# A change to a kernel

A Trainium2 kernel in raw Bass. Each change is traced through the code before it is run; then its result is given, and at the end why.

## The inputs

From the reference program:

~~~python
kernel_name = 'mk_metaformer_d2_conv_nhwc128_r2_41f5a6'
~~~

The reference program's inputs, by name, type and shape:

~~~text
x: float32 [1, 256, 256, 64]
L0_conv_mask: float32 [1, 256, 256]
L0_conv_ln_in_w: float32 [64]
L0_conv_ln_in_b: float32 [64]
L0_conv_w_ap: float32 [64, 64]
L0_conv_b_ap: float32 [64]
L0_conv_w_ag: float32 [64, 64]
L0_conv_b_ag: float32 [64]
L0_conv_w_bp: float32 [64, 64]
L0_conv_b_bp: float32 [64]
L0_conv_w_bg: float32 [64, 64]
L0_conv_b_bg: float32 [64]
L0_conv_ln_out_w: float32 [64]
L0_conv_ln_out_b: float32 [64]
L0_conv_w_z: float32 [64, 64]
L0_conv_b_z: float32 [64]
L0_conv_w_g: float32 [64, 64]
L0_conv_b_g: float32 [64]
L0_ffn_W: float32 [64, 64]
L0_ffn_V: float32 [64, 64]
L0_ffn_gamma: float32 [64]
L0_ffn_beta: float32 [64]
L1_conv_mask: float32 [1, 256, 256]
L1_conv_w_ap: float32 [64, 64]
L1_conv_b_ap: float32 [64]
L1_conv_w_ag: float32 [64, 64]
L1_conv_b_ag: float32 [64]
L1_conv_w_bp: float32 [64, 64]
L1_conv_b_bp: float32 [64]
L1_conv_w_bg: float32 [64, 64]
L1_conv_b_bg: float32 [64]
L1_conv_w_g: float32 [64, 64]
L1_conv_b_g: float32 [64]
L1_conv_w_z: float32 [64, 64]
L1_conv_b_z: float32 [64]
L1_conv_ln_in_w: float32 [64]
L1_conv_ln_in_b: float32 [64]
L1_conv_ln_out_w: float32 [64]
L1_conv_ln_out_b: float32 [64]
L1_ffn_router_w: float32 [64, 8]
L1_ffn_router_b: float32 [8]
L1_ffn_expert_w: float32 [8, 64, 64]
L1_ffn_expert_b: float32 [8, 64]
~~~

## The kernel

This version passes the check below. Parts that the changes do not touch are left out, as marked.

~~~python
from contextlib import ExitStack
import numpy as np
import concourse.bass as bass
from concourse import mybir
F32 = mybir.dt.float32
BF16 = mybir.dt.bfloat16
I32 = mybir.dt.int32
ALU = mybir.AluOpType
ACT = mybir.ActivationFunctionType
AX = mybir.AxisListType
P = 128
N = 256
C = 64
H = 2
R = 4
G = N // R
BLK = 32
NB = N // BLK
RB = NB // H
CH = 2
YROWS = 2 * R
YB = N // YROWS
E = 8
class Scope(ExitStack):
# ... lines 25 to 27 left out
    def sb(self, name, shape, dt=F32):
        return self.enter_context(self.nc.sbuf_tensor(f"{self.tag}_{name}", shape, dt))
    def ps(self, name, shape=(P, 512), dt=F32):
        return self.enter_context(self.nc.psum_tensor(f"{self.tag}_{name}", list(shape), dt))
    def sem(self, name):
        self.sems.append(self.nc.alloc_semaphore(f"{self.tag}_{name}"))
        return self.sems[-1]
# ... lines 35 to 39 left out
def over(ap, n):
    return ap.unsqueeze(len(ap.shape)).to_broadcast(list(ap.shape) + [n])
def constants(nc, ident, ones3, numbers):
    with Scope(nc, "cst") as m:
        made, rows_made = m.sem("made"), m.sem("rows_made")
        with nc.Block() as block:
            @block.vector
            def _(dve):
                dve.memset(ones3[:], 0.0).then_inc(rows_made, 1)
                dve.wait_ge(rows_made, 1)
                for q in range(3):
                    dve.memset(ones3[32 * q:32 * q + 1, :], 1.0).then_inc(rows_made, 1)
            @block.gpsimd
            def _(pool):
                pool.memset(ident[:], 0.0).then_inc(made, 1)
                pool.memset(numbers[:, 0:1], -0.5).then_inc(made, 1)
                pool.memset(numbers[:, 1:2], 1.0).then_inc(made, 1)
                pool.memset(numbers[:, 2:3], 1.5).then_inc(made, 1)
                pool.wait_ge(made, 4)
                pool.affine_select(out=ident[:], in_=ident[:], compare_op=ALU.not_equal, fill=1.0, base=0,
                                   pattern=[[-1, P]], channel_multiplier=1).then_inc(made, 1)
def center_weights(nc, tag, weights, ident, banks, biases=None):
    with Scope(nc, tag) as m:
        center = m.sb("center", [P, P])
        deal = m.sb("deal", [P, P]) if biases else None
        pc = banks
        step, centered = m.sem("step"), m.sem("centered")
        cuts = [(w, bias, at, min(at + 512, w.shape[1])) for w, bias in zip(weights, biases or weights)
                for at in range(0, w.shape[1], 512)]
        with nc.Block() as block:
            @block.vector
            def _(dve):
                if biases:
                    dve.memset(deal[:], 0.0)
                dve.memset(center[:], 0.0).then_inc(step, 1)
                dve.wait_ge(step, 1)
                for h in range(H):
                    if biases:
                        dve.memset(deal[32 * h:32 * h + 1, h * C:(h + 1) * C], 1.0 / C)
                    ins = dve.memset(center[h * C:(h + 1) * C, h * C:(h + 1) * C], -1.0 / C)
                ins.then_inc(step, 1)
                dve.wait_ge(step, 2)
                dve.tensor_tensor(center[:], center[:], ident[:], ALU.add).then_inc(step, 1)
                for n, (w, bias, a, b) in enumerate(cuts):
                    dve.wait_ge(centered, n + 1)
                    dve.tensor_copy(w[:, a:b], pc[n % 2][:, 0:b - a]).then_inc(step, 1)
            @block.tensor
            def _(pe):
                for n, (w, bias, a, b) in enumerate(cuts):
                    pe.wait_ge(step, 3 + max(n - 1, 0))
                    ins = pe.matmul(pc[n % 2][:, 0:b - a], center[:], w[:, a:b], start=True, stop=not biases)
# ... lines 91 to 167 stand in the diff
    scale, eps = kind
    stats = [m.sb(f"ln_stats{q}", [P, tiles // 2, 2, 3]) for q in range(2)]
    var = [m.sb(f"ln_var{q}", [P, tiles]) for q in range(2)]
    rstd = [m.sb(f"ln_rstd{q}", [P, tiles]) for q in range(2)]
    counted, var_made, known, scaled = (m.sem(n) for n in ("ln_counted", "ln_var_made", "ln_known", "ln_scaled"))
    def take_stats(dve, q, pairs, first):
        for k, pair in enumerate(pairs):
            ins = dve.bn_stats(stats[q][:, first + k].rearrange("p t s -> p (t s)"), pair.rearrange("p t c -> p c t"))
        if first + len(pairs) == tiles // 2:
            ins.then_inc(counted, 1)
    def finish_variances(dve, n, q):
        dve.wait_ge(counted, n + 1)
        dve.tensor_scalar(var[q][:].rearrange("p (k t) -> p k t", t=2), stats[q][:, :, :, 2], scale / C, eps,
                          ALU.mult, ALU.add).then_inc(var_made, 1)
    def find_variances(dve, n, q, pairs):
        take_stats(dve, q, pairs, 0)
        finish_variances(dve, n, q)
    def find_scales(pool, n, q):
        pool.wait_ge(var_made, n + 1)
        pool.tensor_tensor(rstd[q][:], var[q][:], numbers[:, 0:1].to_broadcast([P, tiles]), ALU.pow
                           ).then_inc(scaled if shifts else known, 1)
        if shifts:
            pool.wait_ge(scaled, n + 1)
            pool.tensor_tensor(shifts[q][:].rearrange("p (k t) -> p k t", t=2), stats[q][:, :, :, 1],
                               rstd[q][:].rearrange("p (k t) -> p k t", t=2), ALU.mult).then_inc(known, 1)
# ... lines 193 to 201 left out
        self.turn, self.base, self.looped, self.body = turn, base, looped, body
# ... lines 203 to 216 left out
def unit_steps(eng, step, first, last, head, tail, body=8):
# ... lines 218 to 225 left out
def fold_weights(nc, tag, packed, cols, weight, bank):
    with Scope(nc, tag) as m:
        pack = m.sb("pack", [P, P + 2 + cols])
        fold = m.sb("fold", [P, P])
        loaded, made, folded = m.sem("loaded"), m.sem("made"), m.sem("folded")
        with nc.Block() as block:
            @block.sync
            def _(sp):
                sp.dma_start(pack[:], packed).then_inc(loaded, 16)
            @block.vector
            def _(dve):
                dve.wait_ge(loaded, 16)
                dve.tensor_scalar(fold[:], pack[:, 0:P], pack[:, P:P + 1], pack[:, P + 1:P + 2], ALU.mult, ALU.add
                                  ).then_inc(made, 1)
                dve.wait_ge(folded, 1)
                dve.tensor_scalar(weight, bank[:, 0:cols], 1.0 / C, None, ALU.mult).then_inc(made, 1)
            @block.tensor
            def _(pe):
                pe.wait_ge(made, 1)
                pe.matmul(bank[:, 0:cols], fold[:], pack[:, P + 2:], start=True, stop=True).then_inc(folded, 1)
MAGIC = 0x5f3759df - (1 << 22) - (1 << 31)
def conv_project(nc, tag, x, mask, packed, a_res, b_dram, gate_dram, ident, numbers, parts=None):
    KINDS = 5
    COLS = KINDS * C
    HALF = P // 2
    CHUNKS = C // CH
    PIECES = 4
    PIECE = CHUNKS // PIECES
    PER = BLK // R
    B_STORED = 16 * H * PIECES
    T = H * R
    SCALE, EPS = DOUBLE
    with Scope(nc, tag) as m:
        weight = m.sb("weight", [P, COLS])
        tp = m.ps("tp")
# ... lines 261 to 268 left out
        stats = [m.sb(f"stats{q}", [P, 4, T, 3]) for q in range(2)]
        half_var = [m.sb(f"half_var{q}", [P, 4, T]) for q in range(2)]
        shifted = m.sb("shifted", [P, 4 * T], I32)
        guess = m.sb("guess", [P, 4 * T], I32)
        root = m.sb("root", [P, 4, T])
        rstd = [m.sb(f"rstd{q}", [P, 4, T]) for q in range(2)]
# ... lines 275 to 278 left out
        x_in = [m.sem(f"x_in{q}") for q in range(8)]
# ... lines 280 to 282 left out
        y_in, y_turned, summed = m.sem("y_in"), m.sem("y_turned"), m.sem("summed")
        counted, guessed, refined, scaled = (m.sem(n) for n in ("counted", "guessed", "refined", "scaled"))
        xn_act, xn_pool, xt_made, zt_made = (m.sem(n) for n in ("xn_act", "xn_pool", "xt_made", "zt_made"))
        v_made, sig_made, prod_made, masked, seen = (
            m.sem(n) for n in ("v_made", "sig_made", "prod_made", "masked", "seen"))
        REFINES = 14
        FIRST, LAST = -10, G + 4
# ... lines 290 to 294 left out
        def slot(u, i):
            return (u.n * R + i) % 3
        with nc.Block() as block:
# ... lines 298 to 478 left out
            def _(act):
                def normalise(u, part):
# ... lines 481 to 487 left out
                    for i in range(part * R // 2, (part + 1) * R // 2):
                        ins = act.activation(xn[u.mod(2)][:, i, 0, :], xs[u.mod(8)][:, 0, i, :], ACT.Identity,
                                             scale=rstd[q][:, k, i * H:i * H + 1], bias=lift[q][:, k, i * H:i * H + 1])
# ... lines 491 to 519 left out
            def _(pe):
                def turn_y(u):
# ... lines 522 to 525 left out
                    if (u - 1).real:
                        pe.wait_ge(summed, u.n)
# ... lines 528 to 530 left out
                def flip(u):
# ... lines 532 to 541 left out
                def project(u, i):
                    if not u.real:
                        return
                    if i == 0:
                        pe.wait_ge(zt_made, u.n + 1)
                        pe.sem_inc(seen, 1)
                    row = u.n * R + i
                    if row >= 3:
                        pe.wait_ge(prod_made, row - 2)
                        pe.sem_inc(seen, 1)
                    for h in range(H):
                        half = slice(h * HALF, (h + 1) * HALF)
                        pe.matmul(pv[slot(u, i)][:, h, 0:COLS], zt[u.mod(2)][half, i * P:(i + 1) * P], weight[half, :],
                                  start=True, stop=True).then_inc(v_made, 1)
                def step(s):
                    project(s, 0)
                    turn_y(s + 8)
                    project(s, 1)
                    flip(s + 1)
# ... lines 561 to 754 stand in the diff
        average = m.sb("average", [P, P])
        gamma_col, beta_col = m.sb("gamma", [P, 1]), m.sb("beta", [P, 1])
        xs = [m.sb(f"x{q}", [P, H, R, C]) for q in range(4)]
        xn = [m.sb(f"xn{q}", [P, R, H, C]) for q in range(2)]
        zt = [m.sb(f"zt{q}", [P, R * P]) for q in range(2)]
        find_variances, find_scales, rstd, known, (take_stats, finish_variances) = layer_norm(m, H * R, PLAIN, numbers)
        batch = m.sb("batch", [P, G, 6])
        moments = m.sb("moments", [P, 2])
        means, diff, var = m.sb("means", [P, 1]), m.sb("diff", [P, 1]), m.sb("var", [P, 1])
        inv = m.sb("inv", [P, 1])
        tp = [m.ps(f"tp{q}") for q in range(2)]
        po = [m.ps(f"po{q}") for q in range(2)]
        pm = m.ps("pm")
        pm2 = m.ps("pm2")
        x_in = [m.sem(f"x_in{q}") for q in range(4)]
        w_in, zeroed, w_made = m.sem("w_in"), m.sem("zeroed"), m.sem("w_made")
        xn_made, xt_made, zt_made, o_made, wx_made, counted = (
            m.sem(n) for n in ("xn_made", "xt_made", "zt_made", "o_made", "wx_made", "counted"))
        end = m.sem("end")
        inv_made = m.sem("inv_made")
        averaged = m.sem("averaged")
        with nc.Block() as block:
            @block.sync
            def _(sp):
                sp.wait_ge(zeroed, 1)
                for h in range(H):
                    sp.dma_start(weight[h * C:(h + 1) * C, h * C:(h + 1) * C], w_t).then_inc(w_in, 16)
                    sp.dma_start(gamma_col[h * C:(h + 1) * C, :], gamma.unsqueeze(1)).then_inc(w_in, 16)
                    sp.dma_start(beta_col[h * C:(h + 1) * C, :], beta.unsqueeze(1)).then_inc(w_in, 16)
                sp.wait_ge(w_in, 16 * 3 * H)
            @block.vector
            def _(dve):
                dve.memset(weight[:], 0.0).then_inc(zeroed, 1)
        center_weights(nc, tag + "c", [weight[:]], ident, po)
        with nc.Block() as block:
            @block.sync
            def _(sp):
                sp.sem_inc(xn_made, 4)
                with sp.Fori(0, G // 4) as t:
                    for j in range(4):
                        n = t * 4 + j
                        sp.wait_ge(xn_made, n + 1)
                        sp.dma_start(xs[j][:], x[:, :, bass.ds(n * R, R), :]).then_inc(x_in[j], 16)
            @block.vector
            def _(dve):
                at = 0
                for a in range(H):
                    for b in range(H):
                        cols = average[:, a * C:(a + 1) * C]
# ... lines 804 to 810 left out
                def measure(n, t, j):
                    dve.wait_ge(x_in[j], 16 * (t + 1))
                    take_stats(dve, j % 2, [xs[j][:, h, i:i + 2, :] for h in range(H) for i in range(0, R, 2)], 0)
# ... lines 814 to 818 left out
                def count(u):
# ... lines 820 to 855 left out
            def _(pool):
                find_scales(pool, 0, 0)
                find_scales(pool, 1, 1)
                find_scales(pool, 2, 0)
                def unit(u, t, j, ahead):
                    if ahead > 2:
                        find_scales(pool, u + 3, (j + 3) % 2)
                quads(pool, unit)
                pool.wait_ge(end, 2 * H + 6)
                pool.tensor_tensor(inv[:], inv[:], numbers[:, 0:1], ALU.pow).then_inc(inv_made, 1)
            @block.tensor
            def _(pe):
                def flip(n, q):
                    pe.wait_ge(xn_made, n + 5)
                    for i in range(R):
                        ins = pe.transpose(tp[q][:, i * P:(i + 1) * P], xn[q][:, i].rearrange("p h c -> p (h c)"),
                                           ident[:])
                    ins.then_inc(xt_made, 1)
# ... lines 874 to 902 left out
def scan(nc, tag, v_t, wx, scale, shift, y_dram):
    STEPS = 64
    SH = P // STEPS
    CHUNKS = N * H * SH
    WARM = 16
    NY = 8
# ... lines 909 to 921 left out
        pc = m.ps("count")
        v_in, zeroed, started, product, summed, y_made, ends_made, check, counted, again_made = (
            m.sem(n) for n in ("v_in", "zeroed", "started", "product", "summed", "y_made", "ends_made", "check",
                               "counted", "again_made"))
        seen = m.sem("seen")
        CHECKS = 5
        stored = [m.sem(f"stored{q}") for q in range(2)]
# ... lines 929 to 940 left out
        def sweeps(eng, run, sets_flag=False):
# ... lines 942 to 1063 left out
def experts(nc, tag, x, packed, selector, out, ident, numbers):
    T = H * R
    EP = E // 2
    F16 = mybir.dt.float16
    HALF = P // 2
    with Scope(nc, tag) as m:
        pack = m.sb("pack", list(packed.shape))
        cut = {}
        at = 0
        for name, width in EXPERT_PACK:
# ... lines 1074 to 1079 left out
        rest = [m.sb(f"rest{q}", [P, H, R, C]) for q in range(4)]
# ... lines 1081 to 1085 left out
        stats = [m.sb(f"stats{q}", [P, T, 3]) for q in range(2)]
        var = [m.sb(f"var{q}", [P, T]) for q in range(2)]
        rstd = [m.sb(f"rstd{q}", [P, T]) for q in range(2)]
# ... lines 1089 to 1091 left out
        below = m.sb("below", [P, T4, E])
        first = m.sb("first", [P, T4, E])
# ... lines 1094 to 1102 left out
        tp = m.ps("tp")
        rt = m.ps("routing")
        po = m.ps("po")
        tb = m.ps("tb")
        pb = [m.ps(f"spread{q}") for q in range(4)]
        loaded, folded, weights_made = (m.sem(n) for n in ("loaded", "folded", "weights_made"))
        with nc.Block() as block:
            @block.sync
            def _(sp):
                sp.dma_start(pack[:], packed).then_inc(loaded, 16)
                sp.dma_start(select[:].rearrange("p h e c -> p (h e c)"), selector).then_inc(loaded, 16)
            @block.tensor
            def _(pe):
                pe.wait_ge(loaded, 32)
                pe.matmul(pb[0][:, 0:EP * C], cut["center"], cut["expert"], start=True, stop=False)
                pe.matmul(pb[0][:, 0:EP * C], cut["deal"], cut["expert_bias"], start=False, stop=True)
                pe.matmul(pb[1][:, 0:H * E], cut["center"], cut["router"], start=True, stop=False)
                pe.matmul(pb[1][:, 0:H * E], cut["deal"], cut["router_bias"], start=False, stop=True
                          ).then_inc(folded, 1)
            @block.vector
            def _(dve):
                dve.wait_ge(folded, 1)
                dve.tensor_copy(expert[:].rearrange("p e c -> p (e c)"), pb[0][:, 0:EP * C]).then_inc(weights_made, 1)
                dve.tensor_copy(router[:], pb[1][:, 0:H * E]).then_inc(weights_made, 1)
        x_in = [m.sem(f"x_in{q}") for q in range(4)]
        rest_in = [m.sem(f"rest_in{q}") for q in range(4)]
        stored = [m.sem(f"stored{q}") for q in range(4)]
        doubled = [m.sem(f"doubled{q}") for q in range(8)]
        counted, var_made, scaled, multiplied, known, xn_made, xt_made, zt_made, l_made, l_copied = (
            m.sem(n) for n in ("counted", "var_made", "scaled", "multiplied", "known", "xn_made", "xt_made", "zt_made", "l_made", "l_copied"))
# ... lines 1133 to 1136 left out
        e_made, y_copied, y_turned, out_made, seen = (
            m.sem(n) for n in ("e_made", "y_copied", "y_turned", "out_made", "seen"))
        RANK_STEPS, WEIGH_STEPS = 8, 6
        DVE_BLOCKS = 8
        FIRST, LAST, HEAD, TAIL = -12, G + 1, 14, 16
# ... lines 1142 to 1147 left out
        with nc.Block() as block:
# ... lines 1149 to 1389 left out
                def store(u):
                    if not u.real:
                        return
                    act.wait_ge(out_made, u.n + 1)
                    act.dma_start(out[:, :, row_block(u), :], rest[u.mod(4)][:]).then_inc(stored[u.mod(4)], 16)
# ... lines 1395 to 1409 left out
            def _(pe):
# ... lines 1411 to 1441 left out
                def spread_out(u, p):
# ... lines 1443 to 1450 left out
                    rows = wt16[(u.base // 4) % 2][:, u.mod(4) * P:(u.mod(4) + 1) * P]
# ... lines 1452 to 1497 left out
EXPERT_PACK = [("center", P), ("deal", P), ("expert", E // 2 * C), ("router", H * E), ("expert_bias", E // 2 * C),
               ("router_bias", H * E), ("rank", E), ("lower", 1), ("far", 1)]
def pack_experts(router_w, router_b, expert_w, expert_b):
    eye = np.eye(H, dtype=np.float32)
    ones = np.ones((C, C), np.float32)
    part = {
# ... lines 1504 to 1518 left out
    packed = np.concatenate([part[name] for name, _ in EXPERT_PACK], 1)
    row = np.arange(P)
    pick_h, pick_e = row % 16 // E, row % E
    h, e, half = np.arange(H)[:, None, None], 2 * np.arange(E // 2)[None, :, None], (np.arange(P) // C)[None, None, :]
    selector = (pick_h[:, None, None, None] == h) & (pick_e[:, None, None, None] == e + half)
    return packed, selector.reshape(P, -1).astype(np.float16)
def pack_conv(w):
    names = ("ag", "bg", "g", "ap", "bp")
    packed = np.zeros((P, P + 2 + 5 * C), np.float32)
    packed[0:C, 0:P] = np.tile(C * np.eye(C, dtype=np.float32) - 1.0, (1, 2))
    packed[0:C, P] = w["ln_in_w"]
    packed[0:C, P + 1] = w["ln_in_b"]
    packed[C, P + 1] = 1.0
# ... lines 1532 to 1539 stand in the diff
    b_dram = scratch("b_scratch", [H, C // CH, P, H, RB, BLK, CH])
    gate_dram = scratch("gate_scratch", [P, H, N, C])
    t0 = scratch("after_conv0", [P, H, N, C])
    y_dram = scratch("scan_scratch", [P, YB, P, YROWS])
    t1 = scratch("after_scan", [P, H, N, C])
    t2 = scratch("after_conv1", [P, H, N, C])
    with ExitStack() as s:
        ident = s.enter_context(nc.sbuf_tensor("ident", [P, P], F32))
        ones3 = s.enter_context(nc.sbuf_tensor("ones3", [P, P], BF16))
# ... lines 1549 to 1559 stand in the diff
                    scan_input(nc, "si", t0, a["L0_ffn_W_t"], a["L0_ffn_gamma"], a["L0_ffn_beta"], wx, scale, shift,
                               ident, numbers)
                    scan(nc, "sc", a["L0_ffn_V_t"], wx, scale, shift, y_dram)
        experts(nc, "ex", t2, a["expert_pack"], a["expert_select"], out, ident, numbers)
def kernel(**inputs):
    import concourse.bacc as bacc
    from concourse.bass_utils import run_bass_kernel_spmd
    arrays = {}
    for name, value in inputs.items():
        v = np.asarray(value)
        if name == "x":
            v = v.reshape(N, H, P, C).transpose(2, 1, 0, 3)
        elif name.endswith("_mask"):
# ... lines 1573 to 1581 stand in the diff
    nc = bacc.Bacc("TRN2", target_bir_lowering=False, num_devices=1)
    aps = {k: nc.dram_tensor("in_" + k, v.shape, mybir.dt.from_np(v.dtype), kind="ExternalInput").ap()
           for k, v in arrays.items()}
    out = nc.dram_tensor("out_0", (P, H, N, C), F32, kind="ExternalOutput").ap()
    build(nc, aps, out)
    r = run_bass_kernel_spmd(nc, [{"in_" + k: v for k, v in arrays.items()}], core_ids=[0])
    return r.results[0]["out_0"].transpose(2, 1, 0, 3).reshape(1, N, N, C)
~~~

## The check

Each version is built for the chip and then run in the instruction-level simulator with its race detector on. The run must end, and the outputs must be finite and agree with the reference within bounds. A version can fail by a data race, a semaphore race, a deadlock, NaN or inf, wrong values, a read of memory that it has not written, or a refusal by the build. The simulator fills memory that was never written with NaN and refuses most reads of bytes that still belong to an earlier tile.

## Change 1, to the kernel above

~~~diff
--- before.py
+++ after.py
@@ -91,77 +91,6 @@
                     if biases:
                         ins = pe.matmul(pc[n % 2][:, 0:b - a], deal[:], bias[:, a:b], start=False, stop=True)
                     ins.then_inc(centered, 1)
-def prepare_weights(nc, tag, weight, bias3, blocks, gain, offset, ident):
-    width = len(blocks) * H * C
-    with Scope(nc, tag) as m:
-        gain_col = m.sb("gain_col", [P, 1])
-        offset_col = m.sb("offset_col", [P, 1])
-        offset_rows = m.sb("offset_rows", [P, P])
-        bias_rows = m.sb("bias_rows", [P, width])
-        part = [m.sb(f"part{q}", [P, width], BF16) for q in range(3 if bias3 is not None else 0)]
-        folded = [m.ps(f"folded{q}") for q in range(2)]
-        zeroed, loaded, rows, summed, step = (m.sem(n) for n in ("zeroed", "loaded", "rows", "summed", "step"))
-        n_loads = len(blocks) * (H + 1) + 2 * H
-        cuts = [(at, min(at + 512, width)) for at in range(0, width, 512)]
-        with nc.Block() as block:
-            @block.sync
-            def _(sp):
-                sp.wait_ge(zeroed, 3)
-                for k, (matrix, bias) in enumerate(blocks):
-                    for h in range(H):
-                        at = (k * H + h) * C
-                        sp.dma_start(weight[h * C:(h + 1) * C, at:at + C], matrix).then_inc(loaded, 16)
-                    at = k * H * C
-                    sp.dma_start(bias_rows[0:65:32, at:at + H * C].rearrange("q (h c) -> q h c", h=H),
-                                 bias.unsqueeze(0).unsqueeze(0).to_broadcast([3, H, C])).then_inc(loaded, 16)
-                for h in range(H):
-                    sp.dma_start(gain_col[h * C:(h + 1) * C, :], gain.unsqueeze(1)).then_inc(loaded, 16)
-                    sp.dma_start(offset_col[h * C:(h + 1) * C, :], offset.unsqueeze(1)).then_inc(loaded, 16)
-            @block.tensor
-            def _(pe):
-                pe.wait_ge(rows, 1)
-                for q, (a, b) in enumerate(cuts):
-                    pe.matmul(folded[q][:, 0:b - a], offset_rows[:], weight[:, a:b],
-                              start=True, stop=True).then_inc(summed, 1)
-            @block.vector
-            def _(dve):
-                dve.memset(weight[:], 0.0).then_inc(zeroed, 1)
-                dve.memset(bias_rows[:], 0.0).then_inc(zeroed, 1)
-                dve.memset(offset_rows[:], 0.0).then_inc(zeroed, 1)
-                if bias3 is not None:
-                    dve.memset(bias3[:], 0.0).then_inc(step, 1)
-                dve.wait_ge(loaded, 16 * n_loads)
-                dve.wait_ge(zeroed, 3)
-                for q in range(3):
-                    ins = dve.tensor_copy(offset_rows[:, 32 * q:32 * q + 1], offset_col[:])
-                ins.then_inc(rows, 1)
-                dve.wait_ge(summed, len(cuts))
-                for q, (a, b) in enumerate(cuts):
-                    ins = dve.tensor_tensor(bias_rows[:, a:b], bias_rows[:, a:b], folded[q][:, 0:b - a], ALU.add)
-                ins.then_inc(step, 1)
-                dve.tensor_scalar(weight[:], weight[:], gain_col[:], None, ALU.mult).then_inc(step, 1)
-                if bias3 is None:
-                    dve.wait_ge(step, 2)
-                    columns = bias_rows[:].rearrange("p (k h c) -> p k h c", h=H, c=C)
-                    for h in range(H):
-                        dve.memset(columns[32 * h:32 * h + 1, :, 1 - h, :], 0.0)
-                    return
-                at = 3
-                dve.wait_ge(step, at)
-                for q in range(3):
-                    dve.tensor_copy(part[q][:], bias_rows[:]).then_inc(step, 1)
-                    at += 1
-                    dve.wait_ge(step, at)
-                    if q < 2:
-                        dve.tensor_tensor(bias_rows[:], bias_rows[:], part[q][:], ALU.subtract).then_inc(step, 1)
-                        at += 1
-                        dve.wait_ge(step, at)
-                cols = bias3.shape[1]
-                for q in range(3):
-                    ins = dve.tensor_copy(bias3[32 * q:32 * q + 32, :], part[q][32 * q:32 * q + 32, 0:cols])
-                ins.then_inc(step, 1)
-        center_weights(nc, tag + "c", [weight[:]], ident, folded,
-                       [bias_rows[:]] if bias3 is None else None)
 PLAIN = (1.0, 1e-5)
 DOUBLE = (1.0 + 1e-5, 1e-11)
 def layer_norm(m, tiles, kind, numbers, shifts=None):
@@ -561,194 +490,284 @@
                     project(s, 2)
                     project(s, 3)
                 run(pe, step)
-def conv_combine(nc, tag, x, w, a_res, b_dram, gate_dram, out, ident, ones3, numbers):
-    TI = P
-    TILES = [(h, ih) for h in range(H) for ih in range(N // TI)]
-    STEPS = 16
-    SR = TI // STEPS
-    SC = C // STEPS
-    SUBS = SC // CH
-    BUFS = 3
-    TURN = 2 * BUFS
+def newton(pool, numbers, guess, half_var, root, rstd, done, base):
+    three_halves = numbers[:, 2:3].to_broadcast(list(rstd.shape))
+    for k in range(3):
+        was = guess if k == 0 else rstd
+        for j, (out, a, b, op) in enumerate([(root, was, was, ALU.mult), (root, root, half_var, ALU.mult),
+                                             (root, root, three_halves, ALU.subtract), (rstd, was, root, ALU.mult)]):
+            if j or k:
+                pool.wait_ge(done, base + 4 * k + j)
+            pool.tensor_tensor(out, a, b, op).then_inc(done, 1)
+def conv_combine(nc, tag, x, packed, a_res, b_dram, gate_dram, out, ident, ones3, numbers):
+    CHUNKS = C // CH
+    SR = 8
+    STEPS = N // SR
     PAIRS = SR // 2
-    ROUNDS = len(TILES) + 1
-    last_step = len(TILES) * STEPS - 1
+    QUAD = 4 * SR
+    LAST = H * STEPS
+    ROOTS = 12
+    LEAD = 6
+    SAFE = STEPS - 4
     rows = [t.rearrange("p h i c -> p (h i) c") for t in (x, gate_dram, out)]
     with Scope(nc, tag) as m:
         weight = m.sb("weight", [P, H * C])
         bias3 = m.sb("bias3", [P, C], BF16)
-        prepare_weights(nc, tag + "p", weight, bias3, [(w["w_z"], w["b_z"])], w["ln_out_w"], w["ln_out_b"], ident)
-        ptile = [m.sb(f"p{q}", [P, TI, C]) for q in range(2)]
-        bch = [m.sb(f"bch{q}", [P, H, P, CH]) for q in range(BUFS)]
-        gs = [m.sb(f"g{q}", [P, SR, C]) for q in range(2)]
-        pn = m.sb("pn", [P, SR, C])
-        pt = m.sb("pt", [P, PAIRS * P])
-        find_variances, find_scales, rstd, known, _ = layer_norm(m, SR, PLAIN, numbers)
-        psum = [m.ps(f"sum{q}") for q in range(2)]
+        po = [m.ps(f"po{q}") for q in range(2)]
+        fold_projection(nc, tag + "w", packed, weight, bias3, po)
+        ptile = m.sb("p", [P, N, C])
+        room = [m.sb(f"room{q}", [P, 512]) for q in range(6)]
+        stats = m.sb("stats", [P, 4, SR, 3])
+        half_var = m.sb("half_var", [P, QUAD])
+        shifted = m.sb("shifted", [P, QUAD], I32)
+        guess = m.sb("guess", [P, QUAD], I32)
+        root = m.sb("root", [P, QUAD])
+        rstd = [m.sb(f"rstd{q}", [P, 4, SR]) for q in range(2)]
+        psum = [m.ps(f"sum{q}") for q in range(3)]
         tp = [m.ps(f"tp{q}") for q in range(2)]
-        po = [m.ps(f"po{q}") for q in range(2)]
-        b_in = [m.sem(f"b_in{j}") for j in range(BUFS)]
+        gs = room[4:6]
+        b_in = [m.sem(f"b_in{q}") for q in range(6)]
+        x_in = [m.sem(f"x_in{q}") for q in range(4)]
+        g_in = [m.sem(f"g_in{q}") for q in range(2)]
         chunk_used, p_made = m.sem("chunk_used"), m.sem("p_made")
-        x_in = [m.sem(f"x_in{q}") for q in range(2)]
-        g_in = [m.sem(f"g_in{q}") for q in range(2)]
-        pn_made, pt_made, pt_copied, o_made, gated, added, stored = (
-            m.sem(n) for n in ("pn_made", "pt_made", "pt_copied", "o_made", "gated", "added", "stored"))
-        def rounds(eng, body):
-            for r in range(ROUNDS):
-                for q in range(2):
-                    body(r, 0, q, q == 0, False, (0, (r * STEPS + q) * SUBS))
-                with eng.Fori(0, (STEPS - 4) // TURN) as turn:
-                    for k in range(TURN):
-                        body(r, turn * BUFS + (1 + k // 2), k % 2, False, False, (turn, (r * STEPS + 2 + k) * SUBS))
-                for q in range(2):
-                    body(r, STEPS // 2 - 1, q, False, q == 1, (0, ((r + 1) * STEPS - 2 + q) * SUBS))
-        def chunk(at, j):
-            turn, number = at
-            return (number + j) % BUFS, turn * (TURN * SUBS // BUFS) + (number + j) // BUFS
-        def now(part, r, t, q):
-            if r > 0:
-                half = t + (r - 1) * (STEPS // 2)
-                part(half * 2 + q, half, q, r - 1)
-        def behind(part, r, t, q, first):
-            if r > 0 and not (r == 1 and first):
-                half = t + (r - 1) * (STEPS // 2) - (1 - q)
-                part(half * 2 + 1 - q, half, 1 - q, r - 2 if first else r - 1)
-        def before(part, r, t, q, last):
-            if r == 1 and isinstance(t, int) and t == 0 and q == 0:
-                part(0, 0, 0, 0)
-            if r > 0 and not (r == ROUNDS - 1 and last):
-                half = t + (r - 1) * (STEPS // 2) + q
-                part(half * 2 + 1 - q, half, 1 - q, r if last else r - 1)
-        def at_end(part):
-            part(last_step, last_step // 2, 1, len(TILES) - 1)
-        def slot(n, tile, i=None):
-            at = (n - tile * STEPS) * SR
-            return bass.ds(at, SR) if i is None else bass.ds(at + i, 2)
+        counted, guessed, refined = m.sem("counted"), m.sem("guessed"), m.sem("refined")
+        pn_made, flipped, pt_copied, o_made, gated, added = (
+            m.sem(n) for n in ("pn_made", "flipped", "pt_copied", "o_made", "gated", "added"))
+        stored_early, stored_late, stored, seen = (
+            m.sem(n) for n in ("stored_early", "stored_late", "stored", "seen"))
+        def buffer(k):
+            if k < CHUNKS:
+                return k % 6, k // 6, k - 6
+            t = k - CHUNKS
+            q = t % 2
+            first_half = len(range(q, CHUNKS, 6))
+            return q, first_half + t // 2, k - 2 if t >= 2 else max(range(q, CHUNKS, 6))
+        def pn(n):
+            return room[2 if n < STEPS or n % 2 == 0 else 0][:].rearrange("p (i c) -> p i c", c=C)
+        def pt(n):
+            return room[3 if n < STEPS or n % 2 == 0 else 1]
+        def spare(n):
+            return 1 if n <= STEPS else 2
+        def p_rows(n, i, count):
+            at = n % STEPS * SR + i
+            if n < STEPS:
+                return ptile[:, at:at + count, :]
+            return a_res[:, 0, :, at:at + count].rearrange("p c i -> p i c")
+        def x_rows(n):
+            return ptile[:, n % STEPS * SR:(n % STEPS + 1) * SR, :]
         with nc.Block() as block:
             @block.sync
             def _(sp):
-                sp.sem_inc(chunk_used, BUFS)
-                def body(r, t, q, first, last, at):
-                    if r < len(TILES):
-                        for j in range(SUBS):
-                            s = t * 2 + q
-                            buf, _ = chunk(at, j)
-                            sp.wait_ge(chunk_used, (s + r * STEPS) * SUBS + j + 1)
-                            sp.dma_start(bch[buf][:].rearrange("p k j c -> p (k j c)"),
-                                         b_dram[TILES[r][0], bass.ds(s * SUBS + j, 1)]
-                                         .rearrange("n p k b j c -> p (n k b j c)")).then_inc(b_in[buf], 16)
-                rounds(sp, body)
+                def load_b(k):
+                    q, _, last = buffer(k)
+                    if last >= 0:
+                        sp.wait_ge(chunk_used, last + 1)
+                    sp.dma_start(room[q][:], b_dram[k // CHUNKS, k % CHUNKS].rearrange("p k b j c -> p (k b j c)")
+                                 ).then_inc(b_in[q], 16)
+                def load_x(n):
+                    if n < STEPS:
+                        sp.wait_ge(pn_made, n + 1)
+                    elif n % STEPS < SAFE:
+                        sp.wait_ge(stored_early, 16 * SAFE)
+                    else:
+                        sp.wait_ge(stored_late, 16 * (STEPS - SAFE))
+                    if n >= 4:
+                        sp.sem_inc(seen, 1)
+                        sp.wait_ge(added, n - 3)
+                        sp.sem_inc(seen, 1)
+                    sp.dma_start(x_rows(n), rows[0][:, n * SR:(n + 1) * SR, :]).then_inc(x_in[n % 4], 16)
+                for k in range(CHUNKS + 2):
+                    load_b(k)
+                for n in range(STEPS):
+                    load_x(n)
+                    if n + 2 < CHUNKS:
+                        load_b(CHUNKS + n + 2)
+                for n in range(STEPS, LAST):
+                    load_x(n)
             @block.tensor
             def _(pe):
-                pe.sem_inc(pt_made, 1)
-                def add_up(r, s, q, chunks):
-                    _, ih = TILES[r]
-                    n = s + r * STEPS
-                    pe.wait_ge(p_made, n + 1)
-                    for j in range(SUBS):
-                        buf, before_it = chunk(chunks, j)
-                        pe.wait_ge(b_in[buf], (before_it + 1) * 16)
-                        for c in range(CH):
-                            at = (j * CH + c) * TI
-                            for k in range(H):
-                                ins = pe.matmul(psum[q][:, at:at + TI], bch[buf][:, k, :, c],
-                                                a_res[:, k, bass.ds(s * SC + j * CH + c, 1), ih * TI:(ih + 1) * TI],
-                                                start=k == 0, stop=k == H - 1)
-                        ins.then_inc(chunk_used, 1)
-                def flip(n, half, q, tile):
+                def add_up(k):
+                    q, before_it, _ = buffer(k)
+                    b = room[q][:].rearrange("p (k j c) -> p k j c", k=H, c=CH)
+                    pe.wait_ge(b_in[q], (before_it + 1) * 16)
+                    if k >= 3:
+                        pe.wait_ge(p_made, k - 2)
+                    for c in range(CH):
+                        for half in range(H):
+                            ins = pe.matmul(psum[k % 3][:, c * N:(c + 1) * N], b[:, half, :, c],
+                                            a_res[:, half, k % CHUNKS * CH + c, :], start=half == 0, stop=half == H - 1)
+                    ins.then_inc(chunk_used, 1)
+                def flip(n):
                     pe.wait_ge(pn_made, n + 1)
+                    if n >= 2:
+                        pe.wait_ge(pt_copied, n - 1)
                     for j in range(PAIRS):
-                        ins = pe.transpose(tp[q][:, j * P:(j + 1) * P],
-                                           pn[:, 2 * j:2 * j + 2, :].rearrange("p i c -> p (i c)"), ident[:])
-                    ins.then_inc(pt_made, 1)
-                def project(n, half, q, tile):
+                        ins = pe.transpose(tp[n % 2][:, j * P:(j + 1) * P],
+                                           pn(n)[:, 2 * j:2 * j + 2, :].rearrange("p i c -> p (i c)"), ident[:])
+                    ins.then_inc(flipped, 1)
+                def project(n):
                     pe.wait_ge(pt_copied, n + 1)
-                    pe.wait_ge(gated, n + 1)
-                    pe.matmul(po[q][:], ones3[:], bias3[:].unsqueeze(1).to_broadcast([P, SR, C]),
+                    if n >= 2:
+                        pe.wait_ge(gated, n - 1)
+                    pe.matmul(po[n % 2][:], ones3[:], bias3[:].unsqueeze(1).to_broadcast([P, SR, C]),
                               start=True, stop=True)
                     for j in range(PAIRS):
-                        ins = pe.matmul(po[q][:, j * 2 * C:(j + 1) * 2 * C], pt[:, j * P:(j + 1) * P], weight[:],
+                        ins = pe.matmul(po[n % 2][:, j * 2 * C:(j + 1) * 2 * C], pt(n)[:, j * P:(j + 1) * P], weight[:],
                                         start=False, stop=True, skip_group_check=True)
                     ins.then_inc(o_made, 1)
-                def body(r, t, q, first, last, at):
-                    if r < len(TILES):
-                        add_up(r, t * 2 + q, q, at)
-                    behind(project, r, t, q, first)
-                    now(flip, r, t, q)
-                rounds(pe, body)
-                at_end(project)
+                for k in range(CHUNKS):
+                    add_up(k)
+                for n in range(STEPS):
+                    add_up(CHUNKS + n)
+                    if n:
+                        project(n - 1)
+                    flip(n)
+                project(STEPS - 1)
+                for n in range(STEPS, LAST):
+                    flip(n)
+                    if n > STEPS:
+                        project(n - 1)
+                project(LAST - 1)
             @block.vector
             def _(dve):
-                dve.sem_inc(gated, 2)
-                def measure(n, half, q, tile):
-                    dve.wait_ge(p_made, (tile + 1) * STEPS + 2)
-                    find_variances(dve, n, q, [ptile[tile % 2][:, slot(n, tile, i), :] for i in range(0, SR, 2)])
-                def scale(n, half, q, tile):
-                    dve.wait_ge(known, n + 1)
-                    dve.wait_ge(pt_made, n + 1)
-                    dve.tensor_tensor(pn[:], ptile[tile % 2][:, slot(n, tile), :], over(rstd[q][:], C),
-                                      ALU.mult).then_inc(pn_made, 1)
-                def gate(n, half, q, tile):
+                def measure(n):
+                    dve.wait_ge(p_made, CHUNKS if n < STEPS else 2 * CHUNKS)
+                    if n % 4 == 0 and n:
+                        dve.wait_ge(guessed, n // 4 * 3 - 2)
+                    for i in range(0, SR, 2):
+                        ins = dve.bn_stats(stats[:, n % 4, i:i + 2, :].rearrange("p t s -> p (t s)"),
+                                           p_rows(n, i, 2).rearrange("p t c -> p c t"))
+                    ins.then_inc(counted, 1)
+                    if n % 4 == 3:
+                        first_guess(n // 4)
+                def first_guess(quad):
+                    dve.wait_ge(counted, quad * 4 + 4)
+                    if quad:
+                        dve.wait_ge(refined, quad * ROOTS)
+                    dve.tensor_scalar(half_var[:], stats[:, :, :, 2].rearrange("p n i -> p (n i)"), 0.5 / C, 0.5e-5,
+                                      ALU.mult, ALU.add).then_inc(guessed, 1)
+                    dve.wait_ge(guessed, quad * 3 + 1)
+                    dve.tensor_scalar(shifted[:], half_var[:].bitcast(I32), 1, None, ALU.logical_shift_right
+                                      ).then_inc(guessed, 1)
+                    dve.wait_ge(guessed, quad * 3 + 2)
+                    dve.tensor_scalar(guess[:], shifted[:], -1, MAGIC, ALU.mult, ALU.add).then_inc(guessed, 1)
+                def scale(n):
+                    dve.wait_ge(refined, (n // 4 + 1) * ROOTS)
+                    if n:
+                        dve.wait_ge(flipped, n + 1 - spare(n))
+                    else:
+                        dve.wait_ge(chunk_used, CHUNKS)
+                    dve.tensor_tensor(pn(n), p_rows(n, 0, SR), over(rstd[n // 4 % 2][:, n % 4, :], C), ALU.mult
+                                      ).then_inc(pn_made, 1)
+                def gate(n):
                     dve.wait_ge(o_made, n + 1)
-                    dve.wait_ge(g_in[q], (half + 1) * 16)
-                    flat = gs[q][:].rearrange("p i c -> p (i c)")
-                    dve.tensor_tensor(flat, po[q][:], flat, ALU.mult).then_inc(gated, 1)
-                def body(r, t, q, first, last, at):
-                    before(measure, r, t, q, last)
-                    now(scale, r, t, q)
-                    behind(gate, r, t, q, first)
-                rounds(dve, body)
-                at_end(gate)
+                    dve.wait_ge(g_in[n % 2], (n // 2 + 1) * 16)
+                    dve.tensor_tensor(gs[n % 2][:], po[n % 2][:], gs[n % 2][:], ALU.mult).then_inc(gated, 1)
+                for half in range(H):
+                    for n in range(half * STEPS, half * STEPS + LEAD):
+                        measure(n)
+                    for n in range(half * STEPS, (half + 1) * STEPS):
+                        scale(n)
+                        if n + LEAD < (half + 1) * STEPS:
+                            measure(n + LEAD)
+                        if n % STEPS:
+                            gate(n - 1)
+                    gate(n)
             @block.gpsimd
             def _(pool):
-                def rescaling(n, half, q, tile):
-                    find_scales(pool, n, q)
-                def add(n, half, q, tile):
-                    pool.wait_ge(gated, n + 3)
-                    pool.wait_ge(x_in[q], (half + 1) * 16)
-                    at = ptile[tile % 2][:, slot(n, tile), :]
-                    pool.tensor_tensor(at, at, gs[q][:], ALU.add).then_inc(added, 1)
-                def body(r, t, q, first, last, at):
-                    before(rescaling, r, t, q, last)
-                    behind(add, r, t, q, first)
-                rounds(pool, body)
-                at_end(add)
+                def refine(quad):
+                    pool.wait_ge(guessed, quad * 3 + 3)
+                    if quad >= 2:
+                        pool.wait_ge(pn_made, (quad - 1) * 4)
+                    newton(pool, numbers, guess[:].bitcast(F32), half_var[:], root[:],
+                           rstd[quad % 2][:].rearrange("p n i -> p (n i)"), refined, quad * ROOTS)
+                def add(n):
+                    pool.wait_ge(gated, n + 1)
+                    pool.wait_ge(x_in[n % 4], (n // 4 + 1) * 16)
+                    pool.tensor_tensor(x_rows(n), x_rows(n), gs[n % 2][:].rearrange("p (i c) -> p i c", c=C), ALU.add
+                                       ).then_inc(added, 1)
+                for half in range(H):
+                    refine(half * STEPS // 4)
+                    for n in range(half * STEPS, (half + 1) * STEPS):
+                        if n % 4 == 2 and n + 4 < (half + 1) * STEPS:
+                            refine(n // 4 + 1)
+                        if n % STEPS:
+                            add(n - 1)
+                    add(n)
             @block.scalar
             def _(act):
-                act.sem_inc(p_made, 2)
-                def fetch_gate(n, q):
-                    act.dma_start(gs[q][:], rows[1][:, bass.ds(n * SR, SR), :]).then_inc(g_in[q], 16)
-                fetch_gate(0, 0)
-                fetch_gate(1, 1)
-                def take_sums(r, s, q):
-                    n = s + r * STEPS
-                    act.wait_ge(chunk_used, (n + 1) * SUBS + BUFS)
-                    act.activation(ptile[r % 2][:, :, bass.ds(s * SC, SC)].rearrange("p i c -> p c i"),
-                                   psum[q][:].rearrange("p (c i) -> p c i", c=SC), ACT.Copy).then_inc(p_made, 1)
-                def take_flipped(n, half, q, tile):
-                    act.wait_ge(pt_made, n + 2)
-                    act.activation(pt[:], tp[q][:], ACT.Copy).then_inc(pt_copied, 1)
-                    act.dma_start(ptile[tile % 2][:, slot(n, tile), :],
-                                  rows[0][:, bass.ds(n * SR, SR), :]).then_inc(x_in[q], 16)
-                def store(n, half, q, tile):
+                def take_sums(k):
+                    act.wait_ge(chunk_used, k + 1)
+                    c0 = k % CHUNKS * CH
+                    to = ptile[:, :, c0:c0 + CH].rearrange("p i c -> p c i") if k < CHUNKS else a_res[:, 0, c0:c0 + CH, :]
+                    act.activation(to, psum[k % 3][:].rearrange("p (c i) -> p c i", c=CH), ACT.Copy).then_inc(p_made, 1)
+                def fetch_gate(n):
+                    if n >= LAST:
+                        return
+                    act.dma_start(gs[n % 2][:].rearrange("p (i c) -> p i c", c=C), rows[1][:, n * SR:(n + 1) * SR, :]
+                                  ).then_inc(g_in[n % 2], 16)
+                def take_flipped(n):
+                    act.wait_ge(flipped, n + 1)
+                    if n:
+                        act.wait_ge(o_made, n + 1 - spare(n))
+                    act.activation(pt(n)[:], tp[n % 2][:], ACT.Copy).then_inc(pt_copied, 1)
+                def store(n):
                     act.wait_ge(added, n + 1)
-                    act.dma_start(rows[2][:, bass.ds(n * SR, SR), :],
-                                  ptile[tile % 2][:, slot(n, tile), :]).then_inc(stored, 16)
-                    if not isinstance(n, int) or n + 2 <= last_step:
-                        fetch_gate(n + 2, q)
-                def body(r, t, q, first, last, at):
-                    if first:
-                        behind(store, r, t, q, first)
-                        if 2 <= r < len(TILES):
-                            act.wait_ge(stored, 16 * STEPS * (r - 1))
-                    if r < len(TILES):
-                        take_sums(r, t * 2 + q, q)
-                    now(take_flipped, r, t, q)
-                    if not first:
-                        behind(store, r, t, q, first)
-                rounds(act, body)
-                at_end(store)
-                act.wait_ge(stored, 16 * (last_step + 1))
+                    act.dma_start(rows[2][:, n * SR:(n + 1) * SR, :], x_rows(n)).then_inc(
+                        stored_early if n < SAFE else stored_late if n < STEPS else stored, 16)
+                    fetch_gate(n + 2)
+                for k in range(CHUNKS):
+                    take_sums(k)
+                fetch_gate(0)
+                fetch_gate(1)
+                for n in range(STEPS):
+                    take_sums(CHUNKS + n)
+                    take_flipped(n)
+                    if n:
+                        store(n - 1)
+                for n in range(STEPS, LAST):
+                    store(n - 1) if n == STEPS else None
+                    take_flipped(n)
+                    if n > STEPS:
+                        store(n - 1)
+                store(LAST - 1)
+                act.wait_ge(stored, 16 * STEPS)
+def fold_projection(nc, tag, packed, weight, bias3, banks):
+    with Scope(nc, tag) as m:
+        pack = m.sb("pack", [P, 2 * P + 2 + C])
+        fold = m.sb("fold", [P, P])
+        offset = m.sb("offset", [P, P])
+        rest = [m.sb(f"rest{q}", [P, C]) for q in range(2)]
+        part = [m.sb(f"part{q}", [P, C], BF16) for q in range(3)]
+        loaded, made, folded = m.sem("loaded"), m.sem("made"), m.sem("folded")
+        center, matrix, below = pack[:, 0:P], pack[:, P:2 * P], pack[:, 2 * P + 2:]
+        with nc.Block() as block:
+            @block.sync
+            def _(sp):
+                sp.dma_start(pack[:], packed).then_inc(loaded, 16)
+            @block.tensor
+            def _(pe):
+                pe.wait_ge(made, 2)
+                pe.matmul(banks[0][:, 0:P], fold[:], matrix, start=True, stop=True).then_inc(folded, 1)
+                pe.matmul(banks[1][:, 0:C], offset[:], below, start=True, stop=True).then_inc(folded, 1)
+            @block.vector
+            def _(dve):
+                dve.wait_ge(loaded, 16)
+                dve.tensor_scalar(fold[:], center, pack[:, 2 * P:2 * P + 1], None, ALU.mult).then_inc(made, 1)
+                dve.tensor_copy(offset[:], pack[:, 2 * P + 1:2 * P + 2].to_broadcast([P, P])).then_inc(made, 1)
+                dve.wait_ge(folded, 2)
+                dve.tensor_scalar(weight[:], banks[0][:, 0:P], 1.0 / C, None, ALU.mult).then_inc(made, 1)
+                was = banks[1][:, 0:C]
+                for q in range(3):
+                    dve.tensor_copy(part[q][:], was).then_inc(made, 1)
+                    dve.wait_ge(made, 4 + 2 * q)
+                    if q < 2:
+                        dve.tensor_tensor(rest[q][:], was, part[q][:], ALU.subtract).then_inc(made, 1)
+                        dve.wait_ge(made, 5 + 2 * q)
+                        was = rest[q][:]
+                for q in range(3):
+                    ins = dve.tensor_copy(bias3[32 * q:32 * q + 32, :], part[q][32 * q:32 * q + 32, :])
+                ins.then_inc(made, 1)
 def scan_input(nc, tag, x, w_t, gamma, beta, wx, scale, shift, ident, numbers):
     with Scope(nc, tag) as m:
         weight = m.sb("weight", [P, P])
@@ -1532,8 +1551,18 @@
     packed[0:C, P + 2:] = np.concatenate([w["w_" + k] for k in names], 1)
     packed[C, P + 2:] = np.concatenate([w["b_" + k] for k in names])
     return packed
+def pack_projection(w):
+    packed = np.zeros((P, 2 * P + 2 + C), np.float32)
+    packed[:, 0:P] = np.kron(np.eye(2, dtype=np.float32), C * np.eye(C, dtype=np.float32) - 1.0)
+    packed[:, P:2 * P] = np.kron(np.eye(2, dtype=np.float32), w["w_z"])
+    packed[:, 2 * P] = np.tile(w["ln_out_w"], 2)
+    packed[0:C, 2 * P + 1] = w["ln_out_b"]
+    packed[C, 2 * P + 1] = 1.0
+    packed[0:C, 2 * P + 2:] = w["w_z"]
+    packed[C, 2 * P + 2:] = w["b_z"]
+    return packed
 CONV_IN = ["ln_in_w", "ln_in_b", "w_ap", "b_ap", "w_ag", "b_ag", "w_bp", "b_bp", "w_bg", "b_bg", "w_g", "b_g"]
-CONV = ["ln_out_w", "ln_out_b", "w_z", "b_z"]
+CONV_OUT = ["ln_out_w", "ln_out_b", "w_z", "b_z"]
 def build(nc, a, out):
     def scratch(name, shape):
         return nc.dram_tensor(name, shape, F32, kind="Internal").ap()
@@ -1549,11 +1578,10 @@
         numbers = s.enter_context(nc.sbuf_tensor("numbers", [P, 3], F32))
         constants(nc, ident, ones3, numbers)
         for layer, (x, y, parts) in enumerate([(a["x"], t0, None), (t1, t2, (t0, y_dram))]):
-            w = {k: a[f"L{layer}_conv_{k}"] for k in CONV}
             with nc.sbuf_tensor(f"a_res{layer}", [P, H, C, N], F32) as a_res:
                 conv_project(nc, f"cp{layer}", x, a[f"L{layer}_conv_mask"], a[f"L{layer}_conv_pack"], a_res, b_dram, gate_dram, ident,
                              numbers, parts)
-                conv_combine(nc, f"cc{layer}", x, w, a_res, b_dram, gate_dram, y, ident, ones3, numbers)
+                conv_combine(nc, f"cc{layer}", x, a[f"L{layer}_conv_pack_out"], a_res, b_dram, gate_dram, y, ident, ones3, numbers)
             if layer == 0:
                 with nc.sbuf_tensor("wx", [P, P, N], F32) as wx, nc.sbuf_tensor("bn_scale", [P, 1], F32) as scale, \
                         nc.sbuf_tensor("bn_shift", [P, 1], F32) as shift:
@@ -1573,9 +1601,10 @@
             v = v.reshape(N, H, P).transpose(2, 1, 0)
         elif name in ("L0_ffn_W", "L0_ffn_V"):
             name, v = name + "_t", v.T
-        if not name.startswith("L1_ffn") and name[8:] not in CONV_IN:
+        if not name.startswith("L1_ffn") and name[8:] not in CONV_IN + CONV_OUT:
             arrays[name] = np.ascontiguousarray(v)
     for layer in ("L0_conv_", "L1_conv_"):
+        arrays[layer + "pack_out"] = pack_projection({k: np.asarray(inputs[layer + k]) for k in CONV_OUT})
         arrays[layer + "pack"] = pack_conv({k: np.asarray(inputs[layer + k]) for k in CONV_IN})
     arrays["expert_pack"], arrays["expert_select"] = pack_experts(
         *(np.asarray(inputs["L1_ffn_" + k]) for k in ("router_w", "router_b", "expert_w", "expert_b")))
~~~

### Trace

1. Hunks in order.
- `prepare_weights` is removed, including its memsets of `weight`, `bias_rows`, `offset_rows` and `bias3`.
- `newton` is added: four pool ops per round, three rounds, incrementing `refined`.
- `conv_combine` is rewritten. It has one `ptile` [P,256,64], six `room` buffers of 512 fp32, and banks `po` x2, `sum` x3, `tp` x2. The loops are unrolled, with semaphores `b_in`, `x_in`, `g_in`, `chunk_used`, `p_made`, `counted`, `guessed`, `refined`, `pn_made`, `flipped`, `pt_copied`, `o_made`, `gated`, `added`, three store semaphores and `seen`.
- `fold_projection` is added and writes `weight` and `bias3`.
- `pack_projection`, `CONV_OUT`, the `build` call and the host arrays are changed.

2. Space, in bytes per partition.
`a_res` takes 2*64*256*4 = 131072, `ptile` 65536 and `room` 12288, in all 208896. Adding `ident` 512, `ones3` 256 and `numbers` 12 gives 209676. Adding `weight` 512 and `bias3` 128 gives 210316. `stats` 384, four arrays of 128 and `rstd` 256 give 211468. The limit is about 208 KiB, so it fits with about 1,300 left. The `fold_projection` buffers close their scope before `ptile` is allocated. PSUM uses 2+3+2 = 7 of 8 banks.

3. B chunk buffers.
For k < 32 the slot is k % 6, and reuse waits `chunk_used` >= k-5. For k = 32, `max(range(0, 32, 6))` = 30, so the load waits for 31. `first_half` is 6 for both slots, so `b_in[0]` must reach 7*16. k = 33 follows chunk 31, and k = 34 follows chunk 32. Each load into a slot is issued only after its previous reader, which itself waited for the full previous count. Two DMAs therefore never share an open count.

4. Sum banks and the reuse of `a_res`.
`add_up(3)` waits `p_made` 1, and `add_up(63)` waits 61; both are the evacuation of the same bank. For k >= 32, does `take_sums` overwrite operands still needed? It writes `a_res[:, 0, c0:c0 + CH, :]`, the two channels that matmul k read, after `chunk_used` k+1. Later chunks read other channels, so `act.wait_ge(chunk_used, k + 1)` orders it.

5. `room[2..5]` as pn, pt and gates.
`scale(0)` waits `chunk_used` 32. `fetch_gate(0)` follows `take_sums(31)` on ACT, which waited for the same value. For n = 32, pn is `room[2]` and `flipped` >= 32 covers step 31. For n = 33, pn is `room[0]`; `flip(31)` follows `add_up(63)` on PE, and matmuls complete in program order, so `flipped` >= 32 covers the last read of `room[0]`. For n = 34, `flipped` >= 33 covers 32. pt has the same shape through `o_made`.

6. Statistics.
`first_guess(0)` waits `counted` 4. `measure(4)` waits `guessed` 1, the read of `stats`. Quad 2 waits `refined` 24, the end of quad 1. `refine(2)` waits `pn_made` 4, which releases `rstd[0]`. Is the sign of the guess sound? MAGIC is -554214945. Subtracting a shifted pattern near 528482304 gives about -1.08e9, inside int32 and a negative float. Three rounds, each multiplying by a negative factor, end positive.

7. X loads and progress.
`load_x(0)` waits `pn_made` 1. `load_x(4)` waits `added` 1, so `x_in[0]` is consumed before reuse. `load_x(32)` waits `stored_early` 448, the 28 early stores. `scale(4)` needs `refined` 24; pool runs `refine(1)` at n = 2 after `add(0)`, which needs `gate(0)`, issued by DVE at n = 1. `measure(7)`, also issued at n = 1, comes before that gate. No cycle shows in these trips, nor at the last ones: `gate(63)`, `add(63)` and `store(63)` follow `project(63)`.

8. `fold_projection`, matmul part.
`pe.wait_ge(made, 2)` follows two increments, `fold` and `offset`, both over all of [P,P]. `banks[0]` gets 128 columns and `weight[:]` takes all of them. `made` is 3 after `weight`. The q = 0 copy makes 4, the subtract 5, the q = 1 copy 6, the subtract 7 and the q = 2 copy 8, matching `4 + 2 * q` and `5 + 2 * q`. `offset` has identical columns, so every row of `banks[1]` is the folded bias.

9. Which rows of `bias3` are written?
The only writer is `dve.tensor_copy(bias3[32 * q:32 * q + 32, :], part[q][32 * q:32 * q + 32, :])` for q = 0, 1, 2: rows 0-31, 32-63 and 64-95. Rows 96-127 have no writer. The removed function covered them with `dve.memset(bias3[:], 0.0).then_inc(step, 1)`, and the new one has no memset.

10. Are rows 96-127 read?
`pe.matmul(po[n % 2][:], ones3[:], bias3[:].unsqueeze(1).to_broadcast([P, SR, C]), start=True, stop=True)` takes all 128 partitions as the contraction. `ones3` is zero on rows 96-127, but a zero weight does not stop the read, and 0 times NaN or inf is NaN. The first such read is `project(0)` in layer 0.

11. What do those bytes hold?
`bias3` is a fresh tensor in the `cc0` scope, and the region after `a_res` was used by `conv_project`, whose scope has closed. The bytes are therefore either another tile's leftovers or unwritten NaN. Leftover fp32 read as bf16 would also offer low halves with an all-ones exponent. Either way the matmul consumes bytes this tile never wrote. Parts of `Scope` are left out; no printed line clears an allocation.

12. Remaining host hunks.
`pack_projection` is 2P+2+C = 322 columns, equal to `pack`. `below` has row 64 holding the bias, paired with `packed[C, 2 * P + 1] = 1.0`, and rows above 64 are zero on both sides. `CONV_OUT` names leave `arrays` and return in the pack, so `build` finds its keys.

13. Weighing.
The synchronisation traced holds. The missing initialisation of `bias3[96:128]` is independent of schedule and is met at the first projection. The forecast is a refused read of unwritten or stale bytes; NaN in `po` is the same fault's second face if the read is let through.

Verdict before the run: it reads memory that it has not written, or goes out of bounds (chance of passing: 5 in 100).

### Result

The version read memory that it had not written, or went out of bounds.

~~~text
RuntimeError: Attempt to read data for sbuf tensor cc0_bias3 (id: 41) accessed memory that's potentially conflicting with
  - cp0_weight (line 29, 
~~~

## Trying a fix

Steps 9 to 11 found this fault. The read of `cc0_bias3` is the bias matmul in `project`, which takes all 128 partitions; rows 96-127 lack a writer, so their bytes still belong to `cp0_weight`. The message is cut after "line 29, ". No other printed tile of `conv_combine` or `fold_projection` shows this gap.

~~~diff
--- before.py
+++ after.py
@@ -754,4 +754,5 @@
             def _(dve):
                 dve.wait_ge(loaded, 16)
+                dve.memset(bias3[96:128, :], 0.0)
                 dve.tensor_scalar(fold[:], center, pack[:, 2 * P:2 * P + 1], None, ALU.mult).then_inc(made, 1)
                 dve.tensor_copy(offset[:], pack[:, 2 * P + 1:2 * P + 2].to_broadcast([P, P])).then_inc(made, 1)
~~~

The memset gives rows 96-127 the zeros that the removed function supplied, and the three copies fill rows 0-95, so `bias3` is whole. The two ranges are disjoint, so no wait between them is needed. It increments nothing, so every `made` count stands, and it takes no space. Its visibility to PE rests on the block's end, as for the final copies. The remaining risk is a fault in the rewritten pipeline that this early stop hid. Chance of passing: 84 in 100.

The patched version passed the check.

The run confirms that rows 96-127 of `bias3` were the gap, and that no fault the check can see lay behind it; the patched version was not run on a chip. The patch cures the fault: `dve.memset(bias3[96:128, :], 0.0)` writes the missing rows, adds no wait and gives up nothing of the change. Contracting only rows 0-95 of `ones3` and `bias3` in `project` would be another place to mend.

## Why change 1 failed

Every row that a plain matmul (not a transpose) contracts must be written, even where the other operand is zero; the rule comes from the check, which refuses most reads of bytes of an earlier tile. Before the change, the whole-tile memset in `prepare_weights` protected the read.

A chip would read the same leftovers. The low half of an fp32 weight taken as bf16 can be inf or NaN, and zero times that is NaN in IEEE arithmetic. Harm is therefore likely, but it was not run.

The trace in hindsight. Step 9 decided it by listing the rows written, and step 10 supplied the 128-row read. Recounting gives 211468 bytes in step 2, `made` 8 after the last part copy in step 8, and 322 packed columns in step 12. Step 11 left open whether the bytes were leftovers or unwritten and noted that parts of `Scope` are left out; the message settles it as leftovers. Steps 3 to 7 found the ordering sound; the patched version leaves those lines alone and passed the simulator.

To carry over. When a rewrite of a setup routine drops a memset, list the partitions and columns that the remaining writes cover and compare them with all that later instructions read, including the rows of a matmul whose other operand is zero.
